# A change to a kernel

A Trainium2 kernel in Tile for eight cores. Each change is traced through the code before it is run; then its result is given, and at the end why.

## The inputs

From the reference program:

~~~python
kernel_name = 'mk_conv_preact_d1_conv_nchw128_9bf02f'
def setup_float32(seed: int = 0):
    np.random.seed(seed)
    _w = jnp.asarray
    def _rec_inputs():
        import jax
        import jax.numpy as jnp
        _gk = jax.random.key(0)
        x = -0.000296 + 1 * jax.random.normal(jax.random.fold_in(_gk, 1), (160, 128, 32, 32), jnp.float32)
        return x
    x = _rec_inputs()
    def _L0_conv_setup():
        import jax, jax.numpy as jnp
        import numpy as np
        N = 5
        IN_CH = 128
        OUT_CH = 128
        K = 3
        STRIDE = 1
        PAD = 1
        RES_DENOS = (3.0, 5.0)
        def _ste_floor(v):
            return v + jax.lax.stop_gradient(jnp.floor(v) - v)
        key = jax.random.key(0)
        kx, ku = jax.random.split(key)
        D = IN_CH * OUT_CH * K * K
        x = jax.random.normal(kx, (160, IN_CH, 32, 32), dtype=jnp.float32)
        U = jax.random.normal(ku, (N, D), dtype=jnp.float32) * jnp.sqrt(2.0 / D).astype(jnp.float32)
        return {'x': x, 'U': U}
    _L0_conv_all = _L0_conv_setup()
    _L0_conv_in = {k: v for k, v in _L0_conv_all.items() if k in ('U', )}
    del _L0_conv_all
    return {
        "x": x,
        "L0_conv_U": _L0_conv_in["U"],
    }
def setup_inputs():
    return {k: jnp.asarray(v).astype(jnp.bfloat16) for k, v in setup_float32(0).items()}
~~~

## The kernel

This version passes the check below.

~~~python
import concourse.bass as bass
import concourse.tile as tile
from concourse import mybir
from concourse.libnrt import get_dma_mask_from_physical, logical_to_physical_core_id, PhysicalAddress
from concourse.masks import make_identity
BF = mybir.dt.bfloat16
F32 = mybir.dt.float32
ET = mybir.EngineType
ALU = mybir.AluOpType
ACTF = mybir.ActivationFunctionType
AX = mybir.AxisListType
N_ARMS = 256
COUNTS = (4, 4, 5, 5, 5)
SLOTS = 3
MAGIC = 1.5 * 2.0**23
AHEAD = 6
def input_shard_spec():
    return {}
POS = [(s, p) for s in range(5) for p in range(COUNTS[s])]
FIRST = [sum(COUNTS[:s]) for s in range(5)]
N_POS = len(POS)
def image_of(rank, j):
    s, p = POS[j]
    shared = 7 * COUNTS[s]
    q = shared + p if rank == 0 else 7 * p + rank - 1
    if q >= 32:
        return None
    return 5 * q + s
OWN = sum(image_of(0, j) is not None for j in range(N_POS))
MSGS = [(j, h, 2 * j + h) for j in range(3) for h in range(2)]
MSGS += [(j, None, (0, 2, 4, 6, 7, 8)[j % 6]) for j in range(3, N_POS)]
N_SEM = 9
GROUPS = ((1, 2), (4, 5), (3, 6), (7,))
GROUP_OF = {r: g for g, rs in enumerate(GROUPS) for r in rs}
def kernel(tc, ins, outs):
    nc = tc.nc
    x_d = ins["x"].rearrange("b c h w -> c b (h w)")
    u_d = ins["L0_conv_U"].rearrange("n (o k) -> n o k", o=128)
    u_flat = ins["L0_conv_U"].rearrange("n k -> (n k)")
    out_d = outs[0].rearrange("b c h w -> c b (h w)")
    share = 5 * 128 * 1152 // 8
    with (
        tc.sbuf_pool(name="keep", bufs=1) as keep,
        tc.sbuf_pool(name="work", bufs=3) as work,
        tc.psum_pool(name="ps_t", bufs=3) as ps_t,
        tc.psum_pool(name="ps_c", bufs=4) as ps_c,
        tc.psum_pool(name="ps_s", bufs=1) as ps_s,
        tc.manual_schedule(engines={ET.PE, ET.Activation, ET.DVE, ET.SP, ET.Pool}),
    ):
        recv = keep.tile([128, 7, SLOTS * 2048], BF, name="recv")
        every = keep.tile([2, 8, 1], F32, name="every")
        xt = [keep.tile([128, 2048], BF, name=f"x_{i}") for i in range((N_POS + 1) // 2)]
        def part(t, j, h=None):
            at = 1024 * (j % 2)
            return t[:, at : at + 1024] if h is None else t[:, at + 512 * h : at + 512 * h + 512]
        def xs(j, h=None):
            return part(xt[j // 2], j, h)
        ut = [keep.tile([128, 1152], BF, name=f"u_{s}") for s in range(5)]
        wt = [keep.tile([128, 9, 128], BF, name=f"w_{s}") for s in range(5)]
        xp = [keep.tile([128, 34, 34], BF, name=f"xp_{i}") for i in range(4)]
        piece = keep.tile([128, share // 128], BF, name="piece")
        with tc.collective(
            replica_groups=[list(range(8))],
            shared_outs=[recv[:], every[:]],
            sems=len(GROUPS) * N_SEM + SLOTS + 1,
        ) as cc:
            arrived = lambda r, m: cc.sems[GROUP_OF[r] * N_SEM + MSGS[m][2]]
            ack = cc.sems[len(GROUPS) * N_SEM : len(GROUPS) * N_SEM + SLOTS]
            every_sem = cc.sems[len(GROUPS) * N_SEM + SLOTS]
            def load(items, ranged=False):
                for arm in tc.SwitchCoreId([ET.SP], n=N_ARMS):
                    r = arm.logical % 8
                    if ranged:
                        mine = u_flat[r * share : (r + 1) * share].rearrange("(p f) -> p f", p=128)
                        nc.sync.dma_start(out=piece[:], in_=mine)
                    for it in items:
                        if isinstance(it, tuple):
                            if r:
                                nc.sync.dma_start(out=ut[it[1]][:], in_=u_d[it[1]])
                        elif image_of(r, it) is not None:
                            nc.sync.dma_start(out=xs(it), in_=x_d[:, image_of(r, it), :])
            def gate(it):
                dst = ut[it[1]] if isinstance(it, tuple) else xs(it)
                nc.vector.memset(dst[:, :2], 0.0)
            load([0], ranged=True)
            nc.sync.dma_start(out=ut[0][:], in_=u_d[0])
            load([1])
            nc.sync.dma_start(out=ut[1][:], in_=u_d[1])
            warm = keep.tile([128, 512], BF, name="warm")
            nc.vector.memset(warm[:], 0.0)
            ones2 = keep.tile([2, 128], BF, name="ones2")
            nc.vector.memset(ones2[:], 1.0)
            half = keep.tile([128, 1], F32, name="half")
            nc.vector.memset(half[:], -0.5 + 2.0**-20)
            eps = keep.tile([128, 1], F32, name="eps")
            nc.vector.memset(eps[:], 1e-5)
            gmask = keep.tile([128, 128], F32, name="gmask")
            nc.vector.memset(gmask[:], 0.25)
            for t in xp:
                nc.vector.memset(t[:, 0:34:33, :], 0.0)
                nc.vector.memset(t[:, :, 0:34:33], 0.0)
            ident = keep.tile([128, 128], BF, name="ident")
            make_identity(nc, ident[:])
            ident15 = keep.tile([128, 128], BF, name="ident15")
            nc.vector.tensor_scalar(out=ident15[:], in0=ident[:], scalar1=15.0, scalar2=None, op0=ALU.mult)
            g3 = gmask[:].rearrange("p (g k) -> p g k", k=4)
            nc.gpsimd.affine_select(
                out=g3, in_=g3, pattern=[[-4, 32], [0, 4]], compare_op=ALU.is_ge,
                fill=0.0, base=0, channel_multiplier=1,
            )
            nc.gpsimd.affine_select(
                out=g3, in_=g3, pattern=[[4, 32], [0, 4]], compare_op=ALU.is_ge,
                fill=0.0, base=3, channel_multiplier=-1,
            )
            gmask8 = keep.tile([128, 128], F32, name="gmask8")
            nc.gpsimd.tensor_scalar(out=gmask8[:], in0=gmask[:], scalar1=0.5, scalar2=0.0, op0=ALU.mult, op1=ALU.add)
            for s in range(2, 5):
                nc.gpsimd.memset(ut[s][:].bitcast(F32), 0.0)
            root = keep.tile([128, 1], F32, name="root")
            nc.scalar.activation(out=root[:], in_=eps[:], func=ACTF.Sqrt)
            def warm_up(n):
                for _ in range(n):
                    pd = ps_c.tile([128, 512], F32, name="ps")
                    nc.tensor.matmul(pd[:], lhsT=warm[:, :128], rhs=warm[:], start=True, stop=True)
            u3 = [u[:].rearrange("p (i t) -> p i t", t=9) for u in ut]
            turned, scaled = {}, {}
            def w_turn(s, c):
                pw = ps_t.tile([128, 3, 128], F32, name="pw")
                for t in range(3):
                    nc.tensor.matmul(pw[:, t, :], lhsT=u3[s][:, :, 3 * c + t], rhs=ident15[:], start=True, stop=True)
                turned[s, c] = pw
            def w_scale(s, a, b, on_dve=False):
                tf = work.tile([128, b - a, 128], F32, name="tf")
                src = turned[s, a // 3][:, a % 3 : a % 3 + b - a, :]
                if on_dve:
                    nc.vector.tensor_scalar(
                        out=tf[:], in0=src, scalar1=inv[:], scalar2=half[:], op0=ALU.mult, op1=ALU.add
                    )
                else:
                    nc.scalar.activation(out=tf[:], in_=src, func=ACTF.Identity, bias=half[:], scale=inv[:])
                scaled[s, a] = tf
            def w_round(s, a, b):
                tf = scaled.pop((s, a))
                nc.vector.tensor_scalar(
                    out=wt[s][:, a:b, :], in0=tf[:], scalar1=MAGIC, scalar2=-MAGIC, op0=ALU.add, op1=ALU.add
                )
            def bn(j, mv, i):
                st = work.tile([128, 2, 6], F32, name="st")
                for h in range(2):
                    nc.vector.bn_stats(out=st[:, h, :], in_=xs(j, h))
                nc.vector.bn_aggr(out=mv[:, i, :], in_=st[:])
                nc.vector.scalar_tensor_tensor(
                    out=mv[:, i, 1:2], in0=mv[:, i, 0:1], scalar=mv[:, i, 0:1], in1=mv[:, i, 1:2],
                    op0=ALU.mult, op1=ALU.add,
                )
            def spread(mv, n):
                pg = ps_s.tile([128, n, 2], F32, name="pt")
                nc.tensor.matmul(pg[:], lhsT=gmask[:], rhs=mv[:], start=True, stop=True)
                return pg
            junk = keep.tile([128, 1024], BF, name="junk")
            def sums(src, mv, i):
                n = src.shape[1]
                for k, func, scale in ((0, ACTF.Identity, 1.0 / 1024), (1, ACTF.Square, 1.0 / 32)):
                    nc.scalar.activation(
                        out=junk[:, :n], in_=src, func=func, scale=scale, accum_out=mv[:, i, k : k + 1]
                    )
            def deviation(pg, n):
                gm = work.tile([128, n, 2], F32, name="gm")
                nc.vector.tensor_copy(out=gm[:], in_=pg[:])
                var = work.tile([128, n], F32, name="var")
                for i in range(n):
                    nc.vector.scalar_tensor_tensor(
                        out=var[:, i : i + 1], in0=gm[:, i, 0:1], scalar=gm[:, i, 0:1], in1=gm[:, i, 1:2],
                        op0=ALU.mult, op1=ALU.subtract,
                    )
                nc.vector.tensor_scalar(
                    out=var[:], in0=var[:], scalar1=0.0, scalar2=-1.0, op0=ALU.min, op1=ALU.mult
                )
                std = work.tile([128, n], F32, name="std")
                nc.scalar.activation(out=std[:], in_=var[:], func=ACTF.Sqrt, bias=eps[:])
                return gm, std
            def scale_bias(gm, std, n):
                rstd = work.tile([128, n], F32, name="rstd")
                nc.vector.reciprocal(out=rstd[:], in_=std[:])
                nb = work.tile([128, n], F32, name="nb")
                nc.vector.scalar_tensor_tensor(
                    out=nb[:], in0=gm[:, :, 0], scalar=-1.0, in1=rstd[:], op0=ALU.mult, op1=ALU.mult
                )
                return [(rstd[:, i : i + 1], nb[:, i : i + 1]) for i in range(n)]
            def normalise(j, ab):
                nc.scalar.activation(
                    out=xp[j % len(xp)][:, 1:33, 1:33], in_=xs(j).rearrange("p (h w) -> p h w", w=32),
                    func=ACTF.Identity, bias=ab[1], scale=ab[0],
                )
            warm_up(8)
            mm = keep.tile([128, 2], BF, name="mm")
            folds = []
            for i, op in enumerate((ALU.max, ALU.min)):
                fold = keep.tile([128, 360], BF, name=f"fold_{i}")
                nc.vector.tensor_tensor(out=fold[:], in0=piece[:, :360], in1=piece[:, 360:], op=op)
                folds.append(fold)
            for i, op in enumerate((ALU.max, ALU.min)):
                nc.vector.tensor_reduce(out=mm[:, i : i + 1], in_=folds[i][:], axis=AX.X, op=op, negate=i == 1)
            pt = ps_c.tile([2, 128], F32, name="ps")
            nc.tensor.matmul(pt[:], lhsT=mm[:], rhs=ident[:], start=True, stop=True)
            rm = keep.tile([2, 1], F32, name="rm")
            nc.vector.tensor_reduce(out=rm[:], in_=pt[:], axis=AX.X, op=ALU.max)
            cc.remote_dma_broadcast_einops(every[:], rm[:], remote_sem=every_sem, repeat="R p f -> S p R f")
            cc.wait_inc(every_sem, 16, acquire=[every[:]])
            for j in range(N_POS):
                if any(image_of(r, j) is None for r in range(8)):
                    nc.gpsimd.memset(xs(j).bitcast(F32), 0.0)
            gate(2)
            load(range(2, OWN))
            def bn_half(j, h):
                st = keep.tile([128, 6], F32, name=f"st{j}")
                nc.vector.bn_stats(out=st[:], in_=xs(j, h))
                return st
            def bn_moments(st, j):
                mv = keep.tile([128, 1, 2], F32, name=f"mv{j}")
                nc.vector.bn_aggr(out=mv[:, 0, :], in_=st[:])
                nc.vector.scalar_tensor_tensor(
                    out=mv[:, 0, 1:2], in0=mv[:, 0, 0:1], scalar=mv[:, 0, 0:1], in1=mv[:, 0, 1:2],
                    op0=ALU.mult, op1=ALU.add,
                )
                return mv
            def spread_halves(act, dve):
                pg = ps_s.tile([128, 1, 2], F32, name="pt")
                nc.tensor.matmul(pg[:], lhsT=gmask[:], rhs=act[:], start=True, stop=False)
                nc.tensor.matmul(pg[:], lhsT=gmask8[:], rhs=dve[:], start=False, stop=True)
                return pg
            act0 = keep.tile([128, 1, 2], F32, name="act0")
            sums(xs(0, 0), act0, 0)
            act1 = keep.tile([128, 1, 2], F32, name="act1")
            sums(xs(1, 1), act1, 0)
            dve0 = bn_moments(bn_half(0, 1), 0)
            st1 = bn_half(1, 0)
            for c in range(3):
                w_turn(0, c)
            warm_up(2)
            pg = spread_halves(act0, dve0)
            warm_up(4)
            mean0 = keep.tile([128, 1], F32, name="mean0")
            nc.vector.tensor_copy(out=mean0[:], in_=pg[:, 0, 0:1])
            var0 = keep.tile([128, 1], F32, name="var0")
            nc.vector.scalar_tensor_tensor(
                out=var0[:], in0=mean0[:], scalar=mean0[:], in1=pg[:, 0, 1:2], op0=ALU.mult, op1=ALU.subtract,
            )
            nc.vector.tensor_scalar(out=var0[:], in0=var0[:], scalar1=0.0, scalar2=-1.0, op0=ALU.min, op1=ALU.mult)
            std0 = keep.tile([128, 1], F32, name="std0")
            nc.scalar.activation(out=std0[:], in_=var0[:], func=ACTF.Sqrt, bias=eps[:])
            top = keep.tile([2, 1], BF, name="top")
            nc.vector.tensor_reduce(out=top[:], in_=every[:].rearrange("p r f -> p (r f)"), axis=AX.X, op=ALU.max)
            pr = ps_c.tile([128, 1], F32, name="ps")
            nc.tensor.matmul(pr[:], lhsT=ones2[:], rhs=top[:], start=True, stop=True)
            dve1 = bn_moments(st1, 1)
            pg1 = spread_halves(act1, dve1)
            warm_up(3)
            rstd0 = keep.tile([128, 1], F32, name="rstd0")
            nc.vector.reciprocal(out=rstd0[:], in_=std0[:])
            inv = keep.tile([128, 1], F32, name="inv")
            nc.vector.reciprocal(out=inv[:], in_=pr[:])
            w_scale(0, 0, 1)
            nc.vector.tensor_scalar(
                out=xp[0][:, 1:18, 1:33], in0=xs(0)[:, : 17 * 32].rearrange("p (h w) -> p h w", w=32),
                scalar1=mean0[:], scalar2=rstd0[:], op0=ALU.subtract, op1=ALU.mult,
            )
            w_scale(0, 1, 3)
            w_round(0, 0, 1)
            nb0 = keep.tile([128, 1], F32, name="nb0")
            nc.vector.scalar_tensor_tensor(
                out=nb0[:], in0=mean0[:], scalar=-1.0, in1=rstd0[:], op0=ALU.mult, op1=ALU.mult
            )
            w_scale(0, 3, 6)
            w_round(0, 1, 3)
            w_scale(0, 6, 9)
            s2 = keep.tile([128, 1], F32, name="s2")
            nc.vector.tensor_scalar(out=s2[:], in0=pr[:], scalar1=1.0 / 15.0, scalar2=None, op0=ALU.mult)
            w_round(0, 3, 6)
            nc.scalar.activation(
                out=xp[0][:, 18:33, 1:33], in_=xs(0)[:, 17 * 32 :].rearrange("p (h w) -> p h w", w=32),
                func=ACTF.Identity, bias=nb0[:], scale=rstd0[:],
            )
            box = {1: deviation(pg1, 1)}
            w_round(0, 6, 9)
            norm = {}
            before = [[] for _ in range(2 * N_POS)]
            amid = [[] for _ in range(2 * N_POS)]
            def at(where, k, f, *a, **kw):
                where[k].append(lambda: f(*a, **kw))
            def measure(js):
                mv = box[js[0]] = work.tile([128, len(js), 2], F32, name="mv")
                bn(js[0], mv, 0)
                if len(js) > 1:
                    sums(xs(js[1]), mv, 1)
            def finish(js):
                box[js[0]] = deviation(spread(box[js[0]], len(js)), len(js))
            def settle(js):
                for j, ab in zip(js, scale_bias(*box[js[0]], len(js))):
                    norm[j] = ab
            def norm_late(j):
                normalise(j, norm[j])
            def measure_act(j):
                box[j] = work.tile([128, 1, 2], F32, name="mv")
                sums(xs(j), box[j], 0)
            at(before, 1, settle, [1])
            at(before, 1, norm_late, 1)
            at(before, 1, measure, [2])
            at(before, 1, measure_act, 3)
            for j in (2, 3):
                at(amid, j, finish, [j])
                at(before, j + 1, settle, [j])
                at(before, j + 1, norm_late, j)
            for j in range(4, N_POS, 2):
                js = [i for i in (j, j + 1) if i < N_POS]
                at(before, 2 * j - 5, measure, js)
                at(amid, 2 * j - 3, finish, js)
                at(before, 2 * j - 2, settle, js)
                at(before, 2 * j - 2, norm_late, j)
                if len(js) > 1:
                    at(before, 2 * j - 1, norm_late, j + 1)
            for s in range(1, 5):
                for c in range(3):
                    k = 2 * FIRST[s] - 6 + c
                    at(before, k, w_turn, s, c)
                    at(before, k, w_scale, s, 3 * c, 3 * c + 3)
                    at(before, k + 1, w_round, s, 3 * c, 3 * c + 3)
            early, late = [("u", 2), 8, 9, 10, 11, 12], [13, ("u", 3), 14, 15, 16, 17, 18, ("u", 4), 19, 20, 21, 22]
            for i, it in enumerate(early):
                at(before, 1 + i, gate, it)
            at(before, 8, load, early)
            for i, it in enumerate(late):
                at(before, 6 + i, gate, it)
            at(before, 18, load, late)
            for j in range(N_POS):
                s, _ = POS[j]
                pad = xp[j % len(xp)]
                for h in range(2):
                    for f in before[2 * j + h]:
                        f()
                    ps = ps_c.tile([128, 512], F32, name="ps")
                    for t in range(9):
                        if t == 5:
                            for f in amid[2 * j + h]:
                                f()
                        dy, dx = divmod(t, 3)
                        nc.tensor.matmul(
                            ps[:].rearrange("p (h w) -> p h w", w=32), lhsT=wt[s][:, t, :],
                            rhs=pad[:, 16 * h + dy : 16 * h + dy + 16, dx : dx + 32],
                            start=t == 0, stop=t == 8,
                        )
                    nc.vector.scalar_tensor_tensor(
                        out=xs(j, h), in0=ps[:], scalar=s2[:], in1=xs(j, h), op0=ALU.mult, op1=ALU.add
                    )
            def columns(j, h, base=0):
                at = base + 1024 * (j % 2)
                return slice(at, at + 1024) if h is None else slice(at + 512 * h, at + 512 * h + 512)
            def slot(j):
                return j // 2 % SLOTS * 2048
            def bank(j):
                return j // 2
            for arm in tc.SwitchCoreId([ET.Pool, ET.SP], n=N_ARMS):
                me = arm.logical % 8
                chip = arm.logical - me
                phys = lambda rank: PhysicalAddress.from_phys(
                    logical_to_physical_core_id(chip + rank, arm.node_id_4), node_id=arm.node_id_4
                )
                if me:
                    to = phys(0)
                    mask = get_dma_mask_from_physical(arm.pa.phys, to.phys)
                    owned = SLOTS - 1
                    for m, (j, h, _) in enumerate(MSGS):
                        if image_of(me, j) is None:
                            continue
                        if bank(j) > owned:
                            owned = bank(j)
                            cc.wait_inc(ack[owned % SLOTS], 1, block_collective=True)
                        cc.remote_dma(
                            recv[:, me - 1, columns(j, h, slot(j))], xt[j // 2][:, columns(j, h)],
                            remote_sem=arrived(me, m), pid=to.pnc, routing_id=to.rid, dma_engine_mask=mask,
                        )
                else:
                    cc.wait_entry_barrier(synchronizes=[recv[:]])
                    for m, (j, h, _) in enumerate(MSGS):
                        rows = slice(0, 1024) if h is None else slice(512 * h, 512 * h + 512)
                        if image_of(0, j) is not None:
                            nc.sync.dma_start(out=out_d[:, image_of(0, j), rows], in_=xs(j, h))
                        for g in GROUPS:
                            rs = [r for r in g if image_of(r, j) is not None]
                            if rs:
                                cols = columns(j, h, slot(j))
                                mine = recv[:, rs[0] - 1 : rs[-1] : max(rs[-1] - rs[0], 1), cols]
                                count = sum(
                                    get_dma_mask_from_physical(phys(r).phys, arm.pa.phys).bit_count() for r in rs
                                )
                                cc.wait_inc(
                                    arrived(rs[0], m), count, acquire=[recv[:, r - 1, cols] for r in rs]
                                )
                                bs = [image_of(r, j) for r in rs]
                                nc.sync.dma_start(
                                    out=out_d[:, bs[0] : bs[-1] + 1 : max(bs[-1] - bs[0], 1), rows], in_=mine
                                )
                            if j % 2 == 0 or h == 0:
                                continue
                            for r in g:
                                if all(image_of(r, i) is None for i in range(N_POS) if bank(i) == bank(j) + SLOTS):
                                    continue
                                back = get_dma_mask_from_physical(arm.pa.phys, phys(r).phys)
                                at = slot(j)
                                cc.remote_sem_update(
                                    ack[bank(j) % SLOTS], pid=phys(r).pnc, routing_id=phys(r).rid,
                                    dma_engine_mask=back & -back, release=[recv[:, r - 1, at : at + 2048]],
                                )
~~~

## The check

Each version is built for the chip and then run in the instruction-level simulator with its race detector on. The run must end, and the outputs must be finite and agree with the reference within bounds. A version can fail by a data race, a semaphore race, a deadlock, NaN or inf, wrong values, a read of memory that it has not written, or a refusal by the build. The simulator fills memory that was never written with NaN and refuses most reads of bytes that still belong to an earlier tile. Tile gives a tile its slot at its first write; tiles of one tag take their slots in the order in which the code first writes them, while other ready work may be reordered; a deadlock over slots is found when the kernel is built. The race detector takes semaphore waits and drains, with what follows from them, as order. Queue order serves between TensorE's matmuls and transposes, except in the row-tile case below; on another engine it does not order a compute instruction's write after an earlier compute instruction's read, whatever the distance. It also counts as data races, when nothing orders them, two engines on one PSUM bank and 32-partition quadrant, reads included; two matmuls from different row tiles of one tiling mode into one bank and quadrant; and two Pool instructions in which different Q7 cores both read or both write the same 16 partitions, the cores being counted from each operand's start partition. A wait on an engine's compute instruction covers its earlier compute instructions. Most reads of SBUF or PSUM bytes last written under another tensor's name are refused, padding included.

## Change 1, to the kernel above

~~~diff
--- before.py
+++ after.py
@@ -28,10 +28,17 @@
     return 5 * q + s
 OWN = sum(image_of(0, j) is not None for j in range(N_POS))
 MSGS = [(j, h, 2 * j + h) for j in range(3) for h in range(2)]
-MSGS += [(j, None, (0, 2, 4, 6, 7, 8)[j % 6]) for j in range(3, N_POS)]
+MSGS += [(j, None, (1, 2, 4, 6, 7, 8)[j % 6]) for j in range(3, N_POS)]
 N_SEM = 9
-GROUPS = ((1, 2), (4, 5), (3, 6), (7,))
-GROUP_OF = {r: g for g, rs in enumerate(GROUPS) for r in rs}
+GROUPS = (((1,), (2,), (4,), (5, 6), (3,), (7,)), ((1, 2), (4, 5), (3, 6), (7,)))
+N_ARRIVED = len(GROUPS[0]) + len(GROUPS[1]) * (N_SEM - 1)
+def groups_of(m):
+    return GROUPS[min(m, 1)]
+def sem_of(r, m):
+    (g,) = [i for i, rs in enumerate(groups_of(m)) if r in rs]
+    if m == 0:
+        return g
+    return len(GROUPS[0]) + g * (N_SEM - 1) + MSGS[m][2] - 1
 def kernel(tc, ins, outs):
     nc = tc.nc
     x_d = ins["x"].rearrange("b c h w -> c b (h w)")
@@ -62,11 +69,11 @@
         with tc.collective(
             replica_groups=[list(range(8))],
             shared_outs=[recv[:], every[:]],
-            sems=len(GROUPS) * N_SEM + SLOTS + 1,
+            sems=N_ARRIVED + SLOTS + 1,
         ) as cc:
-            arrived = lambda r, m: cc.sems[GROUP_OF[r] * N_SEM + MSGS[m][2]]
-            ack = cc.sems[len(GROUPS) * N_SEM : len(GROUPS) * N_SEM + SLOTS]
-            every_sem = cc.sems[len(GROUPS) * N_SEM + SLOTS]
+            arrived = lambda r, m: cc.sems[sem_of(r, m)]
+            ack = cc.sems[N_ARRIVED : N_ARRIVED + SLOTS]
+            every_sem = cc.sems[N_ARRIVED + SLOTS]
             def load(items, ranged=False):
                 for arm in tc.SwitchCoreId([ET.SP], n=N_ARMS):
                     r = arm.logical % 8
@@ -79,9 +86,13 @@
                                 nc.sync.dma_start(out=ut[it[1]][:], in_=u_d[it[1]])
                         elif image_of(r, it) is not None:
                             nc.sync.dma_start(out=xs(it), in_=x_d[:, image_of(r, it), :])
+            def target(it):
+                return ut[it[1]][:] if isinstance(it, tuple) else xs(it)
             def gate(it):
-                dst = ut[it[1]] if isinstance(it, tuple) else xs(it)
-                nc.vector.memset(dst[:, :2], 0.0)
+                if it in scarce:
+                    nc.vector.memset(target(it).bitcast(F32), 0.0)
+                else:
+                    nc.vector.memset(target(it)[:, :2], 0.0)
             load([0], ranged=True)
             nc.sync.dma_start(out=ut[0][:], in_=u_d[0])
             load([1])
@@ -112,10 +123,11 @@
                 out=g3, in_=g3, pattern=[[4, 32], [0, 4]], compare_op=ALU.is_ge,
                 fill=0.0, base=3, channel_multiplier=-1,
             )
+            folds = [keep.tile([128, 360], BF, name=f"fold_{i}") for i in range(2)]
+            nc.gpsimd.tensor_tensor(out=folds[1][:], in0=piece[:, :360], in1=piece[:, 360:], op=ALU.min)
             gmask8 = keep.tile([128, 128], F32, name="gmask8")
             nc.gpsimd.tensor_scalar(out=gmask8[:], in0=gmask[:], scalar1=0.5, scalar2=0.0, op0=ALU.mult, op1=ALU.add)
-            for s in range(2, 5):
-                nc.gpsimd.memset(ut[s][:].bitcast(F32), 0.0)
+            nc.gpsimd.memset(ut[2][:].bitcast(F32), 0.0)
             root = keep.tile([128, 1], F32, name="root")
             nc.scalar.activation(out=root[:], in_=eps[:], func=ACTF.Sqrt)
             def warm_up(n):
@@ -194,11 +206,7 @@
                 )
             warm_up(8)
             mm = keep.tile([128, 2], BF, name="mm")
-            folds = []
-            for i, op in enumerate((ALU.max, ALU.min)):
-                fold = keep.tile([128, 360], BF, name=f"fold_{i}")
-                nc.vector.tensor_tensor(out=fold[:], in0=piece[:, :360], in1=piece[:, 360:], op=op)
-                folds.append(fold)
+            nc.vector.tensor_tensor(out=folds[0][:], in0=piece[:, :360], in1=piece[:, 360:], op=ALU.max)
             for i, op in enumerate((ALU.max, ALU.min)):
                 nc.vector.tensor_reduce(out=mm[:, i : i + 1], in_=folds[i][:], axis=AX.X, op=op, negate=i == 1)
             pt = ps_c.tile([2, 128], F32, name="ps")
@@ -207,9 +215,11 @@
             nc.vector.tensor_reduce(out=rm[:], in_=pt[:], axis=AX.X, op=ALU.max)
             cc.remote_dma_broadcast_einops(every[:], rm[:], remote_sem=every_sem, repeat="R p f -> S p R f")
             cc.wait_inc(every_sem, 16, acquire=[every[:]])
-            for j in range(N_POS):
-                if any(image_of(r, j) is None for r in range(8)):
-                    nc.gpsimd.memset(xs(j).bitcast(F32), 0.0)
+            scarce = [j for j in range(N_POS) if any(image_of(r, j) is None for r in range(8))] + [("u", 3), ("u", 4)]
+            def clear(n):
+                for _ in range(n):
+                    nc.gpsimd.memset(target(scarce.pop(0)).bitcast(F32), 0.0)
+            clear(3)
             gate(2)
             load(range(2, OWN))
             def bn_half(j, h):
@@ -229,16 +239,21 @@
                 nc.tensor.matmul(pg[:], lhsT=gmask[:], rhs=act[:], start=True, stop=False)
                 nc.tensor.matmul(pg[:], lhsT=gmask8[:], rhs=dve[:], start=False, stop=True)
                 return pg
+            def square_up(src, mv, i, ks):
+                n = src.shape[1]
+                for k in ks:
+                    nc.scalar.activation(
+                        out=junk[:, :n], in_=src, func=(ACTF.Identity, ACTF.Square)[k], scale=(1.0 / 1024, 1.0 / 32)[k],
+                        accum_out=mv[:, i, k : k + 1],
+                    )
             act0 = keep.tile([128, 1, 2], F32, name="act0")
-            sums(xs(0, 0), act0, 0)
             act1 = keep.tile([128, 1, 2], F32, name="act1")
-            sums(xs(1, 1), act1, 0)
-            dve0 = bn_moments(bn_half(0, 1), 0)
+            square_up(xs(0), act0, 0, (0, 1))
             st1 = bn_half(1, 0)
             for c in range(3):
                 w_turn(0, c)
-            warm_up(2)
-            pg = spread_halves(act0, dve0)
+            warm_up(3)
+            pg = spread(act0, 1)
             warm_up(4)
             mean0 = keep.tile([128, 1], F32, name="mean0")
             nc.vector.tensor_copy(out=mean0[:], in_=pg[:, 0, 0:1])
@@ -247,45 +262,45 @@
                 out=var0[:], in0=mean0[:], scalar=mean0[:], in1=pg[:, 0, 1:2], op0=ALU.mult, op1=ALU.subtract,
             )
             nc.vector.tensor_scalar(out=var0[:], in0=var0[:], scalar1=0.0, scalar2=-1.0, op0=ALU.min, op1=ALU.mult)
+            square_up(xs(1, 1), act1, 0, (0,))
             std0 = keep.tile([128, 1], F32, name="std0")
             nc.scalar.activation(out=std0[:], in_=var0[:], func=ACTF.Sqrt, bias=eps[:])
+            square_up(xs(1, 1), act1, 0, (1,))
             top = keep.tile([2, 1], BF, name="top")
             nc.vector.tensor_reduce(out=top[:], in_=every[:].rearrange("p r f -> p (r f)"), axis=AX.X, op=ALU.max)
             pr = ps_c.tile([128, 1], F32, name="ps")
             nc.tensor.matmul(pr[:], lhsT=ones2[:], rhs=top[:], start=True, stop=True)
+            rstd0 = keep.tile([128, 1], F32, name="rstd0")
+            nc.vector.reciprocal(out=rstd0[:], in_=std0[:])
+            def normalise_rows(eng, a, b):
+                eng.tensor_scalar(
+                    out=xp[0][:, 1 + a : 1 + b, 1:33], in0=xs(0)[:, 32 * a : 32 * b].rearrange("p (h w) -> p h w", w=32),
+                    scalar1=mean0[:], scalar2=rstd0[:], op0=ALU.subtract, op1=ALU.mult,
+                )
+            normalise_rows(nc.gpsimd, 0, 8)
+            normalise_rows(nc.gpsimd, 17, 32)
+            clear(5)
+            normalise_rows(nc.vector, 8, 17)
+            inv = keep.tile([128, 1], F32, name="inv")
+            nc.vector.reciprocal(out=inv[:], in_=pr[:])
+            w_scale(0, 0, 1, on_dve=True)
+            w_scale(0, 1, 3)
+            w_scale(0, 3, 6)
+            w_scale(0, 6, 9)
+            w_round(0, 0, 1)
             dve1 = bn_moments(st1, 1)
+            w_round(0, 1, 3)
             pg1 = spread_halves(act1, dve1)
             warm_up(3)
-            rstd0 = keep.tile([128, 1], F32, name="rstd0")
-            nc.vector.reciprocal(out=rstd0[:], in_=std0[:])
-            inv = keep.tile([128, 1], F32, name="inv")
-            nc.vector.reciprocal(out=inv[:], in_=pr[:])
-            w_scale(0, 0, 1)
-            nc.vector.tensor_scalar(
-                out=xp[0][:, 1:18, 1:33], in0=xs(0)[:, : 17 * 32].rearrange("p (h w) -> p h w", w=32),
-                scalar1=mean0[:], scalar2=rstd0[:], op0=ALU.subtract, op1=ALU.mult,
-            )
-            w_scale(0, 1, 3)
-            w_round(0, 0, 1)
-            nb0 = keep.tile([128, 1], F32, name="nb0")
-            nc.vector.scalar_tensor_tensor(
-                out=nb0[:], in0=mean0[:], scalar=-1.0, in1=rstd0[:], op0=ALU.mult, op1=ALU.mult
-            )
-            w_scale(0, 3, 6)
-            w_round(0, 1, 3)
-            w_scale(0, 6, 9)
             s2 = keep.tile([128, 1], F32, name="s2")
             nc.vector.tensor_scalar(out=s2[:], in0=pr[:], scalar1=1.0 / 15.0, scalar2=None, op0=ALU.mult)
             w_round(0, 3, 6)
-            nc.scalar.activation(
-                out=xp[0][:, 18:33, 1:33], in_=xs(0)[:, 17 * 32 :].rearrange("p (h w) -> p h w", w=32),
-                func=ACTF.Identity, bias=nb0[:], scale=rstd0[:],
-            )
             box = {1: deviation(pg1, 1)}
             w_round(0, 6, 9)
             norm = {}
             before = [[] for _ in range(2 * N_POS)]
             amid = [[] for _ in range(2 * N_POS)]
+            after = [[] for _ in range(2 * N_POS)]
             def at(where, k, f, *a, **kw):
                 where[k].append(lambda: f(*a, **kw))
             def measure(js):
@@ -327,10 +342,10 @@
                     at(before, k + 1, w_round, s, 3 * c, 3 * c + 3)
             early, late = [("u", 2), 8, 9, 10, 11, 12], [13, ("u", 3), 14, 15, 16, 17, 18, ("u", 4), 19, 20, 21, 22]
             for i, it in enumerate(early):
-                at(before, 1 + i, gate, it)
+                at(after, i, gate, it)
             at(before, 8, load, early)
             for i, it in enumerate(late):
-                at(before, 6 + i, gate, it)
+                at(after, 5 + i, gate, it)
             at(before, 18, load, late)
             for j in range(N_POS):
                 s, _ = POS[j]
@@ -352,6 +367,8 @@
                     nc.vector.scalar_tensor_tensor(
                         out=xs(j, h), in0=ps[:], scalar=s2[:], in1=xs(j, h), op0=ALU.mult, op1=ALU.add
                     )
+                    for f in after[2 * j + h]:
+                        f()
             def columns(j, h, base=0):
                 at = base + 1024 * (j % 2)
                 return slice(at, at + 1024) if h is None else slice(at + 512 * h, at + 512 * h + 512)
@@ -385,7 +402,7 @@
                         rows = slice(0, 1024) if h is None else slice(512 * h, 512 * h + 512)
                         if image_of(0, j) is not None:
                             nc.sync.dma_start(out=out_d[:, image_of(0, j), rows], in_=xs(j, h))
-                        for g in GROUPS:
+                        for g in groups_of(m):
                             rs = [r for r in g if image_of(r, j) is not None]
                             if rs:
                                 cols = columns(j, h, slot(j))
~~~

### Trace

1. Hunks in order.
- `MSGS`: the index for j%6==0 becomes 1. `GROUPS` becomes two tables, with `groups_of`, `sem_of`, `N_ARRIVED`.
- `sems=`, `arrived`, `ack` and `every_sem` are re-based.
- `target`/`gate`: a full memset on VectorE when the item is in `scarce`.
- `folds[1]` moves to GpSimd; the early memsets of ut[3], ut[4] go.
- The zero fill of xs(8..22) is split into `clear(3)`, `clear(5)` and the gates.
- Statistics of image 0 move wholly to ScalarE (`square_up`), and `spread` replaces `spread_halves`.
- Normalising image 0 is split between GpSimd and VectorE; `nb0` goes; `w_scale(0,0,1)` goes to VectorE; four `tf` tiles precede the first `w_round`.
- Gates move to an `after` list; rank 0 iterates `groups_of(m)`.

2. Semaphore numbering. Message 0 uses groups (1),(2),(4),(5,6),(3),(7), so indices 0..5. For m>=1, `len(GROUPS[0]) + g * (N_SEM - 1) + MSGS[m][2] - 1` gives 6+8g+(id-1), with ids 1..8: g=0 spans 6..13 and g=3 spans 30..37. N_ARRIVED = 6+4*8 = 38. Acks are 38..40, `every_sem` is 41, and the total is 3+38+1 = 42, so the last index exists. No id 0 remains for m>=1, because j=6, 12, 18 now carry id 1. The indices are disjoint.

3. Can a reused semaphore take an increment before the old wait? Id 1 serves m=1 (j=0, h=1), then j=6. j=6 has bank 3 > owned 2, so the sender executes `cc.wait_inc(ack[owned % SLOTS], 1, block_collective=True)` first. Rank 0 sends that ack at m=3 (j=1, h=1), after its waits for m=1 and m=3 on the same group. j=7 on id 2 follows m=2 under the same ack. j=8 on id 4 follows m=4, with bank 4 acked after j=3. j=12 on id 1 has bank 6, acked after j=7, which is past the wait for j=6. Ids 3 and 5 serve once. Both senders of a pair are acked only after the group's wait, so neither can fill the sum early. Message 0's semaphores serve once.

4. Slices for the new group (5,6) at m=0: recv rows 4:6:1; images 5*4=20 and 5*5=25, slice 20:26:5, two images for two rows. Single groups give one row. At m=0, `j % 2 == 0` continues, so the odd grouping never sends acks. Both ends of the transfer use `sem_of`.

5. Zero fill. Rank 0 lacks every position with s>=2 (shared = 35), so the positions in `scarce` are 8..22, plus u3 and u4: 17 items. `clear(3)` pops 8, 9, 10; `clear(5)` pops 11..15. Nine remain: 16..22, u3, u4. Every one is in `late`, gated at after[5+i]: u3 at 6, 16 at 9, u4 at 12, 22 at 16, all before the load at before[18]. Is anything read before its gate? measure(16,17) stands at before[27], w_turn(3) begins at 2*13-6 = 20, w_turn(4) at 30. Item 13, already popped, gets only two columns from its gate, but `clear(5)` filled it whole. ut[2] keeps its GpSimd memset. Early gates land at after[0..5], ahead of before[8]. `scarce` is bound before the first `gate(2)`. 1024 and 1152 bf16 are even counts, so the float32 view fits.

6. `folds[1]`: GpSimd reads `piece` and writes SBUF; no PSUM is touched, and the minimum is an elementwise operation. Both GpSimd neighbours span all 128 partitions from partition 0, so each Q7 core keeps its own 16. The VectorE reduce reads folds[1] across engines, which Tile's dependency tracking synchronises. The broadcast needs `rm`, whose chain (fold, reduce, matmul) precedes the `every_sem` wait, so no rank can block itself.

7. Statistics. `square_up(xs(0), act0, 0, (0, 1))` takes 1024 columns: sum x/1024 and sum (x/32)^2 = sum x^2/1024, full moments. `spread` uses gmask at 0.25 over four channels, giving the group mean. `junk` has 1024 columns. act1 still covers only half, with scale 1/1024, paired with gmask8 (0.125) times the mean of 512: the halves add correctly. Both columns of act1 are written before `spread_halves` reads them. The `pt` tag has one slot; pg's last read is var0, before pg1 is written, and neither var0 nor mean0 waits on pg1.

8. Normalising. GpSimd rows 0..7 write xp rows 1..8, rows 17..31 write 18..32; VectorE rows 8..16 write 9..17. The union is 1..32 without overlap, with columns 1..32 clear of the border memsets. The formula (x-mean)*rstd matches the former bias form. Operands are SBUF, with two [128,1] scalars, both float32, starting at partition 0. The later overwrite of xs(0) by the convolution follows the matmuls, which follow these writes.

9. Do four `tf` tiles on three slots deadlock? Order of first writes: (0,0) on VectorE, then (1,3), (3,6), (6,9) on ScalarE. The fourth must await the release of the first, whose last accessor `w_round(0, 0, 1)` is written later in the code. That instruction is on VectorE and needs only the VectorE scale before it, so it is ready while ScalarE is blocked. What precedes it on VectorE is rstd0 (needing std0, ahead of the scales on ScalarE), the rows and `inv`. bn_moments and later rounds come after it. No edge runs from the fourth scale back to the first round, so the wait resolves. The ScalarE instruction blocked there also holds up the deviation of image 1, which VectorE reaches later.

10. `w_scale(0,0,1)` on VectorE and `w_scale(0,1,3)` on ScalarE both read pw for c=0: 3*128*4 = 1536 bytes, one bank. The Trainium skill's PSUM page says that two engines reading one bank and quadrant together collide, reads included. Is the pair ordered? Both access one tile, and Tile's bank tracker serialises any same-bank pair of two engines within a tensor, reads not excepted. VectorE reading PSUM and writing float32 SBUF is legal.

11. `ps` tag: after pr come three warm-up tiles, then s2 reads pr, then the convolution tiles. Four slots hold pr and three warm-ups; the first convolution tile can wait on s2, which needs no convolution. No cycle.

12. Weighing: the riskiest new accesses are the fourth `tf` and the shared pw bank. The first closes on `w_round(0, 0, 1)` being independent of ScalarE's blocked write, the second on Tile's bank serialisation. A residual doubt is the legality of GpSimd's `tensor_scalar` with two pointer scalars, on which no line objects. The forecast is a pass.

Verdict before the run: it passes the check (chance of passing: 77 in 100).

### Result

The version was refused by the build.

~~~text
AssertionError: tensor_tensor on nc.gpsimd: min with in0 dt.bfloat16, in1 dt.bfloat16 and out dt.bfloat16 has no Pool-engine datapath: with a floating-point out the Pool engine runs only pow, or add, subtract and mult on floating-point inputs (neuron-cc: NCC_IBIR766 "the Pool engine only supports pow/add/subtract/mult for float TensorTensor", or NCC_IXCG966 / NCC_IXCG083 when in0 is a 32- or 64-bit integer); use nc.vector.tensor_tensor
~~~

## Trying a fix

The message refuses `tensor_tensor` on `nc.gpsimd` with `min` and bfloat16 for in0, in1 and out. With a floating-point output the Pool engine runs only pow, or add, subtract and mult. The one such instruction is the line `nc.gpsimd.tensor_tensor(out=folds[1][:], ... op=ALU.min)`: `piece` and both `folds` tiles are `BF`. The change set it off by taking the minimum out of the VectorE loop; step 6 looked at memory and cores, not at the operation. A repair can compute the same 360-column minimum on an engine that has it. VectorE ran it in the passing kernel, so the line goes there, beside the maximum fold and before both reductions. The other Pool arithmetic uses only subtract, mult and add in `tensor_scalar`, so no second `min` or `max` needs moving.

~~~diff
--- before.py
+++ after.py
@@ -125,5 +125,4 @@
             )
             folds = [keep.tile([128, 360], BF, name=f"fold_{i}") for i in range(2)]
-            nc.gpsimd.tensor_tensor(out=folds[1][:], in0=piece[:, :360], in1=piece[:, 360:], op=ALU.min)
             gmask8 = keep.tile([128, 128], F32, name="gmask8")
             nc.gpsimd.tensor_scalar(out=gmask8[:], in0=gmask[:], scalar1=0.5, scalar2=0.0, op0=ALU.mult, op1=ALU.add)
@@ -208,4 +207,5 @@
             mm = keep.tile([128, 2], BF, name="mm")
             nc.vector.tensor_tensor(out=folds[0][:], in0=piece[:, :360], in1=piece[:, 360:], op=ALU.max)
+            nc.vector.tensor_tensor(out=folds[1][:], in0=piece[:, :360], in1=piece[:, 360:], op=ALU.min)
             for i, op in enumerate((ALU.max, ALU.min)):
                 nc.vector.tensor_reduce(out=mm[:, i : i + 1], in_=folds[i][:], axis=AX.X, op=op, negate=i == 1)
~~~

Both folds are again VectorE instructions on the operands of the passing kernel, so this refusal cannot recur, and no tile or semaphore is added. The build stopped early, so later lines are untried: the Pool `tensor_scalar` with two pointer scalars, and the fourth `tf` on three slots. The first uses subtract and mult; the second is released by a VectorE round that does not need the blocked ScalarE write. A pass is more likely than not. Chance of passing: 77 in 100.

The patched version passed the check.

The run confirms that the refusal came from the Pool minimum, and that the rest of the change builds and passes with that fold on VectorE; the patched version was not run on a chip. The patch cures the fault and adds no ordering beyond the fold's own place in the VectorE code. It gives up one part of the change, the minimum fold on GpSimd.

## Why change 1 failed

The deciding rule comes from the message: it limits which ALU operations the Pool engine's `tensor_tensor` may run once the output is floating-point, and a minimum is outside that list whatever its partitions or ordering. Before the change these lines were protected because the loop issued both folds as `nc.vector.tensor_tensor` with `op=op`, so no two-tensor minimum reached Pool.

On a chip. The build refuses this version, so no program exists and nothing reaches a chip.

The trace in hindsight. Step 6 went wrong. It said "no PSUM is touched, and the minimum is an elementwise operation", and so assumed that any elementwise operation is legal on GpSimd. The memory, partitions and ordering were checked, but not the operation against the engine and dtype. The printed code shows the ingredients, `nc.gpsimd`, `ALU.min` and `BF`, on a line that had moved from `nc.vector`. The list of allowed operations is printed only in the message, though someone who knows the Pool engine's rules could apply it to that line.

Step 12 placed its doubt on another new GpSimd call, the `tensor_scalar` in `normalise_rows` with two pointer scalars. The patched version keeps that call, and it built and ran there.

Step 9's claim that the fourth `tf` does not deadlock also stands, since those lines remain in the patched version.

To carry over. When a change moves a two-tensor operation from VectorE to GpSimd, check its ALU operation together with its dtypes: with a floating-point output, Pool takes only pow, or add, subtract and mult on floating-point inputs, so a bfloat16 minimum is refused.
